# A change to a kernel

A Trainium2 kernel in raw Bass for eight cores. Each change is traced through the code before it is run; then its result is given, and at the end why.

## The inputs

From the reference program:

~~~python
kernel_name = 'mk_decoder_preln_d2_seqx_r8_15be74'
~~~

The reference program's inputs, by name, type and shape, before any split over the cores:

~~~text
x: float32 [4, 256, 256]
ctx_1024: float32 [4, 256, 128]
L0_attn_w_q: float32 [256, 256]
L0_attn_w_k: float32 [256, 256]
L0_attn_w_v: float32 [256, 256]
L0_attn_w_o: float32 [256, 256]
L0_xattn_in_proj_w: float32 [256, 128]
L0_xattn_conv_w: float32 [256, 1, 4]
L0_xattn_conv_b: float32 [256]
L0_xattn_x_proj_w: float32 [40, 256]
L0_xattn_dt_proj_w: float32 [256, 8]
L0_xattn_dt_proj_b: float32 [256]
L0_xattn_A_log: float32 [256, 16]
L0_xattn_D: float32 [256]
L0_ffn_c_fc: float32 [256, 1024]
L0_ffn_c_proj: float32 [256, 1024]
L1_attn_key: float32 [2, 256, 256]
L1_attn_value: float32 [2, 256, 256]
L1_attn_Wqkv: float32 [768, 256]
L1_attn_Wproj: float32 [256, 256]
L1_attn_bproj: float32 [256]
L1_xattn_Wq: float32 [256, 2048]
L1_xattn_Wk: float32 [128, 2048]
L1_xattn_Wv: float32 [128, 2048]
L1_xattn_Wo: float32 [2048, 256]
L1_xattn_gq: float32 [128]
L1_xattn_gk: float32 [128]
L1_ffn_wg: float32 [32, 256]
L1_ffn_w1: float32 [32, 256, 96]
L1_ffn_v1: float32 [32, 256, 96]
L1_ffn_w2: float32 [32, 96, 256]
~~~

## The kernel

This version passes the check below. Parts that the changes do not touch are left out, as marked.

~~~python
from contextlib import ExitStack
import concourse.bass as bass
from concourse import mybir
F32 = mybir.dt.float32
BF16 = mybir.dt.bfloat16
I32 = mybir.dt.int32
F32R = mybir.dt.float32r
ALU = mybir.AluOpType
ACT = mybir.ActivationFunctionType
AX = mybir.AxisListType
P = 128
B, S, D = 4, 256, 256
T = B * S // P
KD = D // P
TOK = B * S
CD = 128
H, HD = 16, 16
NS, DR, TAPS = 16, 8, 4
CSEG = S + TAPS - 1
F = 1024
KF = F // P
NCORES = 8
OH = H // B
OW = OH * HD
WAC = 3 * OW
XH, XD = 16, 128
XW = XH * XD
E, EF, TOPK = 32, 96, 8
GE = 4
NG = E // GE
GW = GE * EF
GT = GW // P
EPS = 1e-5
SBANKS = (0, 1)
DECAY_BANKS = (3, 6)
PAIRS = P // (2 * HD)
WO_BANKS = (4, 5, 0, 1)
GATED_BANKS = (0, 1, 4, 5)
CONTEXT_BANKS = ((6, 7), (2, 3))
# ... lines 40 to 45 stand in the diff
ROOT_FACTOR = ROOT_PART ** 5 * 3 / 8
NEG = -1e30
CPC = TAPS + 3 + NS
CREDIT = 4
class Own:
    def __init__(self, eng, sem):
        self.eng, self.sem, self.n = eng, sem, 0
    def __call__(self, ins):
        ins.then_inc(self.sem, 1)
        self.n += 1
        self.eng.wait_ge(self.sem, self.n)
def decoder(nc, a, out, b_scratch):
    with ExitStack() as ctx:
        def sb(name, shape, dt=F32):
# ... lines 60 to 76 left out
        mv = sb("mv", [P, T, 2])
        nv = sb("nv", [P, T])
        ny = sb("ny", [P, T])
        nt = sb("nt", [P, T])
# ... lines 81 to 83 left out
        QK = sb("QK", [P, 2, KD, TOK])
        QT, KT = QK[:, 0], QK[:, 1]
        ATTN = sb("ATTN", [P, 4224])
        V = ATTN[:, 0:2176].rearrange("p (t h d) -> p t h d", t=T, h=H)
# ... lines 88 to 91 left out
        rden = sb("rden", [P, 2, H])
# ... lines 93 to 102 left out
        CTXP = sb("CTXP", [P, B * CSEG])
        CTX = CTXP.rearrange("p (b l) -> p b l", b=B)
        CF = sb("CF", [P, KD, F])
        CPT = sb("CPT", [P, KF, D], BF16)
# ... lines 107 to 117 left out
        Y = sb("Y", [P, KD, TOK])
# ... lines 119 to 125 left out
        QS = CPT[:].rearrange("p k n -> p (k n)").bitcast(F32)[:, 0:B * P].rearrange("p (b q) -> p b q", b=B)
        ATO = sb("ATO", [P, B * OH, HD])
# ... lines 128 to 130 left out
        rdo = sb("rdo", [P, B * OH])
        VV = ATTN[:, 0:2 * XW].rearrange("p (t n) -> p t n", t=2)
        WKV = QK[:].rearrange("p a k n -> p (a k n)").rearrange("p (w n) -> p w n", w=2)
        KTC = QK[:].rearrange("p a k n -> p (a k n)").rearrange("p (h s) -> p h s", h=XH)
# ... lines 135 to 137 left out
        QO = X[:].rearrange("p t e -> p (t e)").rearrange("p (h b q) -> p h b q", h=OH, b=B)
# ... lines 139 to 156 left out
        CP = shared("CP", [P, KF, D])
# ... lines 158 to 163 left out
        inw = shared("inw", [P, KD, CD])
# ... lines 165 to 179 left out
        CFR = shared("CFR", [P, KD, F], F32R)
# ... lines 181 to 193 left out
        W2 = [w.rearrange("p (i e) -> p i e", e=D) for w in (W2A[:], CF[:].rearrange("p k n -> p (k n)"), KRAW[1])]
        together = (("inw", "pch_xpw"), ("own", "dtw"), ("wa", "wp", "bp", "gqk_wg"), ("we5", "we6"), ("w2_1", "w2_2"))
        group = {n: g for g in together for n in g}
        first = {n: group.get(n, (n,))[0] for n in a}
        whole = {n: 16 * len(group.get(n, (n,))) for n in a}
        load_sems = {n: sem(f"load_{n}") for n in a if first[n] == n}
        load = {n: load_sems[first[n]] for n in a}
# ... lines 201 to 204 left out
        def ev(name):
            if name not in names:
                names[name] = sem(name)
            return names[name]
# ... lines 209 to 213 left out
        def _(sp):
            def get(name, dst):
                sp.dma_start(dst, a[name]).then_inc(load[name], 16)
            get("inw", inw[:])
            get("pch_xpw", pch_xpw[:])
            get("x", X[:])
            get("ctxT", CTX[:, :, TAPS - 1:])
            get("w0", W0.rearrange("p k n -> p (k n)").rearrange("p (j k o) -> p j k o", j=4, k=KD))
            get("own", own_[:])
            get("dtw", dtw[3 * 2 * NS:, :])
            get("cf", CF[:])
            get("cp", CP[:])
            get("wa", WA[:])
            get("wp", WP[:])
            get("bp", bp[:])
            get("gqk_wg", gqk_wg[:])
            sp.wait_ge(ev("xd"), 2)
            sp.dma_start(b_scratch, XR[0:NS, :]).then_inc(ev("b_saved"), 16)
            sp.wait_ge(ev("b_saved"), 16)
            for n in range(NS):
                if n == 1:
                    sp.wait_ge(ev("dt_sum"), KD)
                if n >= len(BROWS):
# ... lines 237 to 244 stand in the diff
            get("wo", WO)
            sp.wait_ge(ev("pj_mm"), T)
            get("we4", WE[4])
            sp.wait_ge(ev("xn_t"), 8)
            get("we5", WE[5])
            get("we6", WE[6])
            sp.wait_ge(ev("kv_mm3"), 2)
            sp.wait_ge(ev("q_mm3"), 2)
            for g in range(4):
                get("we%d" % g, WE[g])
            get("w2_0", W2[0])
            sp.wait_ge(ev("s_mm3"), 8)
            get("we7", WE[7])
            sp.wait_ge(ev("kt_mm"), XH // 2)
            get("w2_1", W2[1])
            get("w2_2", W2[2])
            for name in load:
                sp.wait_ge(load[name], whole[name])
            sp.wait_ge(ev("x_final"), 1)
            sp.dma_start(out, XO[:]).then_inc(ev("stored"), 16)
            sp.wait_ge(ev("stored"), 16)
        @block.gpsimd
        def _(pool):
            own = Own(pool, own_p)
            pool.sem_inc(ev("y_acc"), CREDIT)
# ... lines 270 to 286 left out
            pool.wait_ge(load["inw"], whole["inw"])
            pool.wait_ge(load["pch_xpw"], whole["pch_xpw"])
# ... lines 289 to 294 left out
            def root(n, y, v):
                pool.wait_ge(ev("var"), n)
                pool.tensor_tensor(y, v, mhalf[:, 0:v.shape[-1]], ALU.pow).then_inc(ev("root"), 1)
            own(pool.memset(BC[:], 0.0))
            own(pool.tensor_tensor(comb[:], identf[:, 0:2 * NS], identf[:, 2 * NS:4 * NS], ALU.add))
            own(pool.tensor_tensor(comb[:], comb[:], identf[:, 4 * NS:6 * NS], ALU.add))
# ... lines 301 to 304 left out
            for j in range(4):
                pool.tensor_scalar(T2f[:, j * KD * D:(j + 1) * KD * D], W0f[:, j * KD * D:(j + 1) * KD * D],
                                   sw[:, j:j + 1], MAGIC, ALU.mult, ALU.add).then_inc(ev("w0_scaled"), 1)
# ... lines 308 to 313 left out
            for j in range(4):
                pool.tensor_scalar(W0T[:, j].rearrange("p k o -> p (k o)"), T2f[:, j * KD * D:(j + 1) * KD * D], -MAGIC,
                                   1.0, ALU.add, ALU.mult).then_inc(ev("w0t"), 1)
            pool.wait_ge(load["own"], whole["own"])
            for c in range(2):
                cs = slice(c * 512, c * 512 + 512)
# ... lines 320 to 328 left out
            def scan_inputs(m):
                n, half = m // 2, slice(m % 2 * 512, m % 2 * 512 + 512)
                pool.wait_ge(ev("b_row%d" % (n % len(BROWS))), 16 * (n // len(BROWS) + 1))
                if m >= 2:
                    pool.wait_ge(ev("scan"), CREDIT + 2 * (m - 2) + KD)
                pool.tensor_tensor(DBU[m % 2], DTU[:, :, half],
                                   BROWS[n % len(BROWS)][:, half].unsqueeze(1).broadcast_to([P, KD, 512]), ALU.mult
                                   ).then_inc(ev("dbu"), 1)
            def sum_states(m):
                pool.wait_ge(ev("cm"), CREDIT + m + 1)
                pool.wait_ge(ev("y_acc"), CREDIT + m)
                ys = Y[:, :, m % 2 * 512:m % 2 * 512 + 512]
                pool.tensor_tensor(ys, ys, PROD[:, m % 2].rearrange("p (k b) l -> p k (b l)", k=KD), ALU.add
                                   ).then_inc(ev("y_acc"), 1)
            pool.wait_ge(ev("dt_sum"), KD)
            half = slice(TOK // 2, TOK)
            pool.tensor_tensor(DTU[:, 0, half], DT[:, 0, half], U[:, 0, half], ALU.mult).then_inc(ev("dt_ready"), 1)
# ... lines 346 to 354 left out
            lo, hi = slice(0, T // 2), slice(T // 2, T)
            root(1, ny[:, lo], nv[:, lo])
            root(2, ny[:, hi], nv[:, hi])
            root(3, ny[:, lo], nv[:, lo])
            root(4, ny[:, hi], nv[:, hi])
            for i in range(T):
# ... lines 361 to 364 left out
                pool.tensor_scalar(QZ[:, i % 2, :], SQ[:, i % 2, :], -MAGIC, 1.0, ALU.add, ALU.mult
                                   ).then_inc(ev("qz"), 1)
                pool.wait_ge(ev("norm_root"), 1)
                t, q = i // 4, i % 4
                keys = KRAW[t][:, q * 512:q * 512 + 512].rearrange("p (h d) -> p h d", h=4)
                norms = rk[:, t * XH + 4 * q:t * XH + 4 * q + 4].unsqueeze(2).broadcast_to([P, 4, XD])
                pool.tensor_tensor(keys, keys, norms, ALU.mult).then_inc(ev("kn"), 1)
                if i == 5:
                    pool.wait_ge(ev("w_hi"), 1)
                    pool.tensor_tensor(WA2[1][:], WA[:], WA2[0][:].bitcast(F32), ALU.subtract).then_inc(ev("w_lo"), 1)
            root(5, ny[:, lo], nv[:, lo])
            root(6, ny[:, hi], nv[:, hi])
            root(7, ny[:, 0:1], nv[:, 0:1])
            root(8, ny[:, 0:1], nv[:, 0:1])
        @block.scalar
# ... lines 380 to 385 stand in the diff
            act.wait_ge(load["w0"], whole["w0"])
            for j in range(4):
                act.activation(U.rearrange("p k n -> p (k n)")[:, j * KD * D:(j + 1) * KD * D],
                               W0f[:, j * KD * D:(j + 1) * KD * D],
                               ACT.Abs, accum_out=absW[:, j:j + 1]).then_inc(ev("abs_w"), 1)
            act.wait_ge(ev("abs_w"), 4)
            act.wait_ge(load["cf"], whole["cf"])
            act.activation(U.rearrange("p k n -> p (k n)"), CF[:].rearrange("p k n -> p (k n)"), ACT.Abs,
                           accum_out=absW[:, 4:5]).then_inc(ev("abs_w"), 1)
            act.wait_ge(ev("abs_w"), 5)
            act.wait_ge(load["cp"], whole["cp"])
            act.activation(U.rearrange("p k n -> p (k n)"), CP[:].rearrange("p k n -> p (k n)"), ACT.Abs,
                           accum_out=absW[:, 5:6]).then_inc(ev("abs_w"), 1)
            act.wait_ge(ev("abs_w"), 6)
            for c in range(2):
                for k in range(KD):
                    act.wait_ge(ev("conv_mm"), 2 * c + k + 1)
                    act.activation(U[:, k, c * 512:c * 512 + 512], bank[4 + 2 * c + k][:], ACT.Silu,
# ... lines 404 to 410 left out
                for k in range(KD):
                    act.wait_ge(ev("dt_mm"), 2 * c + k + 1)
                    act.activation(T1[:, k, c * 512:c * 512 + 512], bank[5 + 2 * c - k][:], ACT.Abs,
                                   bias=pch[:, k, TAPS + 2:TAPS + 3]).then_inc(ev("dt_abs"), 1)
            act.wait_ge(ev("xq"), T)
            x_rows(0)
            act.wait_ge(ev("xq_t"), 1)
            act.activation(XQT[:, 0, :], bank[0][:].bitcast(BF16), ACT.Copy).then_inc(ev("xqt"), 1)
            x_rows(1)
            magnitudes(0)
            for c in range(2):
                act.wait_ge(ev("sbc_mm"), c + 1)
                act.activation(SBC[:, c * 512:c * 512 + 512], bank[2 + c][:], ACT.Copy).then_inc(ev("sbc"), 1)
# ... lines 424 to 429 stand in the diff
                act.wait_ge(ev("qk_mm0"), 4 + i + 1)
# ... lines 431 to 438 stand in the diff
                    t = 2 * i + j
                    ins = act.activation(V[:, t, :, 0:HD], bank[2 + i][:, j * D:(j + 1) * D].rearrange(
                        "p (h d) -> p h d", h=H), ACT.Copy, scale=co[:, t:t + 1])
                ins.then_inc(ev("v_out0"), 1)
            def exponentials(b, u):
                g, nk = H * b + u, 1 + u % 2
                act.wait_ge(ev("mx0"), g + 1)
                act.wait_ge(ev("t_mm0"), CREDIT + g - 1)
                sbank = bank[SBANKS[u % len(SBANKS)]]
                for j in range(2):
                    ins = act.activation(PR[:, u % 2, j, 0:nk * P], sbank[:, j * S:j * S + nk * P], ACT.Exp,
                                         bias=mx[:, u % 4, j:j + 1])
                ins.then_inc(ev("exp0"), 1)
            def probs_out(b, u):
                g, nk = H * b + u, 1 + u % 2
                act.wait_ge(ev("t_mm0"), CREDIT + g + 1)
                act.wait_ge(ev("o_mm0"), CREDIT + g - 1)
                act.activation(PT[:, u % 2, :, 0:nk, :], bank[2][:].rearrange(
                    "p (j k q) -> p j k q", j=2, k=2)[:, :, 0:nk, :], ACT.Copy).then_inc(ev("pt0"), 1)
            def decay(m):
                half = slice(m % 2 * 512, m % 2 * 512 + 512)
                for k in range(KD):
                    act.wait_ge(ev("scan"), CREDIT + 2 * m + k - 1)
                    act.activation(DECAY[k][:].rearrange("p (b l) -> p b l", b=2)[:, :, 1:],
                                   DT[:, k, half].rearrange("p (b l) -> p b l", b=2)[:, :, 1:],
                                   ACT.Exp, scale=A2[:, k, m // 2:m // 2 + 1]).then_inc(ev("da"), 1)
# ... lines 465 to 471 left out
            def key_rows(n):
                b, hp = n // (H // 2), n % (H // 2)
                if n % (H // 2 * 2) == 0:
                    act.wait_ge(ev("k_out"), 2 + b)
                if n >= PAIRS:
                    act.wait_ge(ev("s_mm0"), CREDIT + 2 * (n - PAIRS) + 2)
                act.activation(KM[:, hp % PAIRS, :], KT[:, hp // PAIRS, b * S:(b + 1) * S], ACT.Copy,
                               scale=own_[:, 8 + hp % PAIRS:9 + hp % PAIRS]).then_inc(ev("km"), 1)
            key_rows(0)
            key_rows(1)
            act.wait_ge(ev("a_neg"), 1)
            act.wait_ge(ev("dt_ready"), 2)
            decay(0)
            for g in range(H * B):
                exponentials(g // H, g % H)
                if g >= 1:
                    probs_out((g - 1) // H, (g - 1) % H)
                if g % 2 == 0 and g // 2 + 2 < H // 2 * B:
                    key_rows(g // 2 + 2)
                if g % 2 == 0 and g:
# ... lines 492 to 498 stand in the diff
                               ).then_inc(ev("ck_out"), 1)
                act.wait_ge(ev("ck_out"), u + 1)
                for j in range(4):
                    h = 4 * q + j
                    ins = act.activation(sqj[:, j % 2, j // 2 * XD:(j // 2 + 1) * XD], KRAW[t][:, h * XD:(h + 1) * XD],
# ... lines 504 to 521 stand in the diff
                act.wait_ge(ev("ln1"), half + 1)
# ... lines 523 to 532 stand in the diff
                    act.wait_ge(ev("xn_t"), 4 * (L - 2) + n + 1)
                    act.activation(XN2[0][:, n % 2, n // 2 * 512:n // 2 * 512 + 512], bank[XN_BANKS[L][n]][:], ACT.Copy
                                   ).then_inc(ev("xn_hi"), 1)
            act.wait_ge(ev("gated"), B)
            for u in range(4, 7):
                context(u)
            high(2, 0)
            context(7)
            for i in range(T + 2):
                if i == 3:
                    act.wait_ge(load["wa"], whole["wa"])
                    act.activation(WA2[0][:], WA[:], ACT.Copy).then_inc(ev("w_hi"), 1)
                if i < T:
                    act.wait_ge(ev("fc_mm"), i + 1)
                    if i >= 2:
                        act.wait_ge(ev("qz"), i - 1)
                    for c in range(2):
                        ins = act.activation(RL[:, i % 2, c * 512:c * 512 + 512], bank[2 * (i % 2) + c][:], ACT.Relu,
                                             scale=swi[:, 4:5])
                    ins.then_inc(ev("relu"), 1)
                    act.wait_ge(ev("relu"), i + 1)
                    act.activation(SQ[:, i % 2, :], RL[:, i % 2, :], ACT.Square).then_inc(ev("square"), 1)
                    if i == 0:
                        high(2, 1)
                if i >= 2:
                    t = i - 2
                    act.wait_ge(ev("qz_t"), t + 1)
                    if t >= 2:
# ... lines 561 to 566 stand in the diff
                act.activation(KTC[:, 2 * p:2 * p + 2, :].rearrange("p h s -> p (h s)"), bank[KT_BANKS[p]][:], ACT.Copy,
                               scale=g2[:]).then_inc(ev("kt_out"), 1)
            high(3, 0)
            for p in range(XH // 4):
                cross_keys_out(p)
            high(3, 1)
            for c in range(2):
                act.wait_ge(ev("kv_mm3"), c + 1)
                act.activation(KV3[:, c * 512:c * 512 + 512], bank[4 + c][:], ACT.Copy).then_inc(ev("kv_out3"), 1)
            def own_exp(u):
                act.wait_ge(ev("mx3"), u + 1)
                if u >= 2:
                    act.wait_ge(ev("t_mm3"), u - 1)
                for j in range(2):
                    ins = act.activation(PR[:, u % 2, j, :], bank[1 + u % 3][:, j * S:(j + 1) * S], ACT.Exp,
# ... lines 582 to 604 left out
            def cross_exp(p):
# ... lines 606 to 608 left out
                for j in range(2):
                    h = 2 * p + j
                    ins = act.activation(PR[:, p % 2, j, :], bank[(2, 3, 0)[p % 3]][:, j * S:(j + 1) * S], ACT.Exp,
# ... lines 612 to 617 left out
                act.activation(PT[:, p % 2], bank[4 + p % 2][:].rearrange("p (j k q) -> p j k q", j=2, k=2), ACT.Copy
                               ).then_inc(ev("cross_pt"), 1)
            def cross_heads_out(p):
                act.wait_ge(ev("cross_o_mm"), p + 1)
                if p >= 2:
                    act.wait_ge(ev("cross_y_mm"), p - 1)
                act.activation(OT[:, p % 2].rearrange("p j q -> p (j q)"), bank[6 + p % 2][:, 0:2 * P], ACT.Copy
                               ).then_inc(ev("cross_ot"), 1)
            for p in range(XH // 2 + 2):
                if p < XH // 2:
                    cross_exp(p)
                if 1 <= p <= XH // 2:
                    cross_probs_out(p - 1)
                if p >= 2:
# ... lines 632 to 637 stand in the diff
                    act.wait_ge(ev("moe_h"), g - 1)
                act.activation(SG[:, g % 2, :], bank[2 + 2 * (g % 2)][:, 0:GW], ACT.Silu).then_inc(ev("moe_sg"), 1)
            def hidden_out(g):
                act.wait_ge(ev("moe_t_mm"), g + 1)
                if g >= 2:
                    act.wait_ge(ev("moe_y_mm"), g - 1)
                act.activation(HT3[:, g % 2, :], bank[6 + g % 2][:, 0:GW], ACT.Copy).then_inc(ev("moe_ht"), 1)
            for g in range(NG + 1):
                if g < NG:
                    silu(g)
                if g >= 1:
                    hidden_out(g - 1)
        @block.vector
        def _(dve):
            own = Own(dve, own_v)
            def inverse_root(src, mul, add, out_scale, v, y, t, i):
                c = (ROOT_FACTOR * out_scale) ** -2
                own(dve.tensor_scalar(v, src, mul * c, add * c, ALU.mult, ALU.add))
                own(dve.tensor_scalar(i, v.bitcast(I32), 1, None, ALU.arith_shift_right))
                own(dve.tensor_scalar(y.bitcast(I32), i, -1.0, float(ROOT_BITS), ALU.mult, ALU.add))
                own(dve.tensor_tensor(t, y, y, ALU.mult))
                own(dve.scalar_tensor_tensor(t, t, -1.0, v, ALU.mult, ALU.mult))
                own(dve.scalar_tensor_tensor(y, t, ROOT_STEP1, y, ALU.add, ALU.mult))
                own(dve.tensor_tensor(t, y, y, ALU.mult))
                own(dve.scalar_tensor_tensor(t, t, -1.0, v, ALU.mult, ALU.mult))
                own(dve.scalar_tensor_tensor(t, t, ROOT_STEP2[0], t, ALU.add, ALU.mult))
                return dve.scalar_tensor_tensor(y, t, ROOT_STEP2[1], y, ALU.add, ALU.mult)
            def sums(tiles):
                for t in tiles:
                    ins = dve.bn_stats(stats[:, t, :], X[:, t, :])
                own(ins)
                for t in tiles:
                    ins = dve.bn_aggr(mv[:, t, :], stats[:, t, :])
                own(ins)
            def variance(n, v, src):
                dve.tensor_scalar(v, src, EPS, None, ALU.add).then_inc(ev("var"), 1)
                dve.wait_ge(ev("root"), n)
            def deviations(n, tiles):
                ts = slice(tiles[0], tiles[-1] + 1)
                variance(n, nv[:, ts], mv[:, ts, 1])
            def normalise(event, tiles):
                for t in tiles:
                    dve.tensor_scalar(XN[:, t, :], X[:, t, :], mv[:, t, 0:1], ny[:, t:t + 1], ALU.subtract, ALU.mult
                                      ).then_inc(ev(event), 1)
            halves = (range(T // 2), range(T // 2, T))
            def quantise(src):
                own(dve.tensor_reduce(am[:], src[:], AX.X, ALU.max, apply_absolute_value=True))
                own(dve.tensor_scalar(am[:], am[:], EPS, None, ALU.max))
# ... lines 686 to 688 left out
                for t in range(T):
                    ins = dve.tensor_scalar(src[:, t, :], src[:, t, :], sx[:, t:t + 1], MAGIC, ALU.mult, ALU.add)
# ... lines 691 to 697 left out
            for name in ("cm", "scan", "on0"):
                dve.sem_inc(ev(name), CREDIT)
            dve.wait_ge(load["x"], whole["x"])
            sums(range(T))
            own(inverse_root(mv[:, :, 1], 1.0, EPS, 1.0, nv[:], ny[:], nt[:], ni[:]))
            normalise("ln0", range(T))
            dve.wait_ge(ev("mean_mm"), 1)
            own(dve.tensor_scalar(swi[:, 0:4], bank[2][:, 0:4], 1.0 / (D * D), EPS, ALU.mult, ALU.max))
# ... lines 706 to 708 left out
            dve.wait_ge(load["own"], whole["own"])
# ... lines 710 to 714 left out
            def queries(i):
                dve.wait_ge(ev("qk_mm0"), i + 1)
                cs = slice(i // 2 * 512, i // 2 * 512 + 512)
                dve.scalar_tensor_tensor(QT[:, i % 2, cs], bank[i][:], cq[:, 0:1], SBC[:, cs], ALU.mult, ALU.mult
                                         ).then_inc(ev("q_raw"), 1)
            def b_and_c(c):
                cs = slice(c * 512, c * 512 + 512)
                dve.wait_ge(ev("xd"), c + 1)
                own(dve.tensor_copy(BCH[:, cs], XR[0:3 * 2 * NS, cs]))
                own(dve.scalar_tensor_tensor(BCF[:, cs], BCH[:, cs], cpart[:, 0:1], XR[0:3 * 2 * NS, cs],
                                             ALU.mult, ALU.add))
                own(dve.tensor_copy(BCH[:, cs], BCF[:, cs]))
                dve.scalar_tensor_tensor(BC[0:3 * 2 * NS, cs], BCH[:, cs], cpart[:, 1:2], BCF[:, cs], ALU.mult, ALU.add
                                         ).then_inc(ev("bc"), 1)
            def relu(c):
                for k in range(KD):
                    dve.wait_ge(ev("dt_abs"), 2 * c + k + 1)
                    dve.tensor_scalar(DT[:, k, c * 512:c * 512 + 512], bank[5 + 2 * c - k][:],
                                      pch[:, k, TAPS + 2:TAPS + 3], 0.0, ALU.add, ALU.max).then_inc(ev("dt_relu"), 1)
# ... lines 734 to 742 left out
            dve.tensor_scalar(T1, T2, 1.0, 1.0, ALU.add, ALU.subtract).then_inc(ev("dt_round"), 1)
# ... lines 744 to 750 left out
            for k in range(KD):
                ins = dve.tensor_tensor(DT[:, k], DT[:, k], T1[:, k], ALU.add)
            own(ins)
            for k in range(KD):
                dve.wait_ge(ev("dt_ln"), k + 1)
                dve.tensor_tensor(DT[:, k], DT[:, k], T3[:, k], ALU.add).then_inc(ev("dt_sum"), 1)
            dve.wait_ge(ev("dt_sum"), KD)
            half = slice(0, TOK // 2)
            dve.tensor_tensor(DTU[:, 0, half], DT[:, 0, half], U[:, 0, half], ALU.mult)
            dve.tensor_tensor(DTU[:, 1], DT[:, 1], U[:, 1], ALU.mult).then_inc(ev("dt_ready"), 1)
            def maxima(b, u):
                nk = 1 + u % 2
                sbank = bank[SBANKS[u % len(SBANKS)]]
                dve.wait_ge(ev("s_mm0"), CREDIT + H * b + u + 1)
                dve.tensor_reduce(mx[:, u % 4, :], sbank[:].rearrange("p (j k) -> p j k", j=2)[:, :, 0:nk * P],
                                  AX.X, ALU.max, negate=True).then_inc(ev("mx0"), 1)
            def scan(m):
                dve.wait_ge(ev("dbu"), m + 1)
                dve.wait_ge(ev("cm"), CREDIT + m)
                for k in range(KD):
                    dve.wait_ge(ev("da"), 2 * m + k + 1)
                    dve.tensor_tensor_scan(ST[:, k], DECAY[k][:], DBU[m % 2][:, k], 0.0, ALU.mult, ALU.add
                                           ).then_inc(ev("scan"), 1)
            def read_out(m):
                dve.wait_ge(ev("c_mm"), m + 1)
                dve.wait_ge(ev("scan"), CREDIT + 2 * m + KD)
                dve.wait_ge(ev("y_acc"), CREDIT + m - 1)
# ... lines 778 to 780 left out
            def attention_out(b, qt):
                dve.wait_ge(ev("o_mm0"), CREDIT + H * b + H - 1 + qt)
                if b == 0:
                    dve.wait_ge(ev("b_saved"), 16)
                o = bank[4 + qt][:, 0:H * (HD + 1)].rearrange("p (h d) -> p h d", h=H)
                own(dve.reciprocal(rden[:, qt], o[:, :, HD]))
                dve.tensor_tensor(ATT[:, 2 * b + qt, :].rearrange("p (h d) -> p h d", h=H), o[:, :, 0:HD],
                                  rden[:, qt].unsqueeze(2).broadcast_to([P, H, HD]), ALU.mult
                                  ).then_inc(ev("on0"), 1)
            def ahead(g):
                if g < H * B:
                    maxima(g // H, g % H)
            ahead(0)
            ahead(1)
            for m in range(2 * NS):
                ahead(2 * m + 2)
                scan(m)
                if m and 2 * m % H == 0:
                    attention_out(2 * m // H - 1, 0)
                ahead(2 * m + 3)
                read_out(m)
                if m and 2 * m % H == 0:
                    attention_out(2 * m // H - 1, 1)
            dve.wait_ge(ev("mean_mm"), 2)
            own(dve.tensor_scalar(swi[:, 4:6], bank[6][:, 4:6], 1.0 / (D * F), EPS, ALU.mult, ALU.max))
            dve.reciprocal(sw[:, 4:6], swi[:, 4:6]).then_inc(ev("scales"), 1)
            attention_out(B - 1, 0)
            attention_out(B - 1, 1)
            dve.wait_ge(ev("on0"), CREDIT + 2 * B)
# ... lines 810 to 815 stand in the diff
                    for j in range(2):
                        t = 2 * i + j
# ... lines 818 to 828 stand in the diff
            for b in range(B):
                dve.wait_ge(ev("sz"), 2 * b + 2)
                dve.tensor_tensor(gt[:, b], Y[:, :, b * S:(b + 1) * S], zs[:, b], ALU.mult
                                  ).then_inc(ev("gated"), 1)
            def add_gated(batches):
                for b in batches:
                    dve.wait_ge(ev("gated_t"), b + 1)
                    ins = dve.tensor_tensor(X[:, 2 * b:2 * b + 2, :], X[:, 2 * b:2 * b + 2, :],
                                            bank[GATED_BANKS[b]][:].rearrange("p (t e) -> p t e", t=2), ALU.add)
                own(ins)
            def low(L, half):
                for n in (2 * half, 2 * half + 1):
                    part = (slice(None), n % 2, slice(n // 2 * 512, n // 2 * 512 + 512))
                    dve.wait_ge(ev("xn_hi"), 4 * (L - 2) + n + 1)
                    dve.tensor_tensor(XN2[1][part], bank[XN_BANKS[L][n]][:], XN2[0][part].bitcast(F32), ALU.subtract
# ... lines 844 to 852 stand in the diff
            normalise("ln", halves[1])
            def root(src, out_scale, n, dst):
                inverse_root(src, 1.0 / XD, EPS, out_scale, src, dst, nwt[:, 0:n], nwi[:, 0:n]
                             ).then_inc(ev("norm_root"), 1)
            dve.wait_ge(load["gqk_wg"], whole["gqk_wg"])
            dve.tensor_tensor(g2[:], gqk[:, 0:1], gqk[:, 1:2], ALU.mult).then_inc(ev("g2"), 1)
            dve.wait_ge(ev("ssk"), 8)
            root(ssk[:], 1.0, 2 * XH, rk[:])
            for i in range(T + 3):
                if i < T:
                    dve.wait_ge(ev("relu"), i + 1)
                    own(dve.tensor_reduce(rm[:, i:i + 1], RL[:, i % 2, :], AX.X, ALU.max))
                    own(dve.tensor_scalar(rm[:, i:i + 1], rm[:, i:i + 1], rm[:, i:i + 1], EPS, ALU.mult, ALU.max))
                    own(dve.reciprocal(rx[:, i:i + 1], rm[:, i:i + 1]))
                    own(dve.tensor_scalar(rx[:, i:i + 1], rx[:, i:i + 1], 255.0, None, ALU.mult))
                    dve.wait_ge(ev("square"), i + 1)
                    dve.tensor_scalar(SQ[:, i % 2, :], SQ[:, i % 2, :], rx[:, i:i + 1], MAGIC, ALU.mult, ALU.add
# ... lines 870 to 872 left out
                if i >= 3:
                    t = i - 3
                    if i == T:
                        dve.wait_ge(ev("ffn_out"), T // 2)
                        sums(halves[0])
                    elif i == T + 1:
                        deviations(5, halves[0])
                    elif i == T + 2:
                        normalise("ln", halves[0])
                    dve.wait_ge(ev("qz"), t + 1)
                    dve.wait_ge(ev("pj_mm"), t + 1)
                    dve.scalar_tensor_tensor(X[:, t, :], bank[6 + t % 2][:, 0:D], co2[:, t:t + 1], X[:, t, :],
                                             ALU.mult, ALU.add).then_inc(ev("ffn_out"), 1)
            dve.wait_ge(ev("ffn_out"), T)
            sums(halves[1])
            low(3, 0)
            deviations(6, halves[1])
            normalise("ln", halves[1])
            dve.wait_ge(load["own"], whole["own"])
            own(dve.tensor_scalar(XO[:], X[:, 0, :], own_[:, 0:1], None, ALU.mult))
            dve.scalar_tensor_tensor(XO[:], X[:, 1, :], own_[:, 1:2], XO[:], ALU.mult, ALU.add).then_inc(ev("own_x"), 1)
            dve.wait_ge(ev("own_x"), 1)
            low(3, 1)
            def own_queries(c):
                dve.wait_ge(ev("q_mm3"), c + 1)
                q = bank[6 + c][:].rearrange("p (b h n) -> p b h n", b=2, h=2)
                dst = QS[:, 2 * c:2 * c + 2, :]
                own(dve.tensor_scalar(dst, q[:, :, 0, :], own_[:, 0:1], None, ALU.mult))
                own(dve.scalar_tensor_tensor(dst, q[:, :, 1, :], own_[:, 1:2], dst, ALU.mult, ALU.add))
                for h in range(OH):
                    dve.tensor_scalar(QO[:, h, 2 * c:2 * c + 2], dst, own_[:, 2 + h:3 + h], None, ALU.mult
# ... lines 904 to 917 left out
            o = bank[4][:, 0:B * OH * (HD + 1)].rearrange("p (h d) -> p h d", h=B * OH)
            own(dve.reciprocal(rdo[:], o[:, :, HD]))
            dve.tensor_tensor(ATO[:], o[:, :, 0:HD], rdo[:].unsqueeze(2).broadcast_to([P, B * OH, HD]), ALU.mult
# ... lines 921 to 924 left out
            own(dve.tensor_tensor(XO[:], XO[:], bank[1][:, 0:D], ALU.add))
            def own_layernorm(xt_bank, n):
                own(dve.bn_stats(stats[:, 0, :], XO[:]))
                own(dve.bn_aggr(mv[:, 0, :], stats[:, 0, :]))
                variance(6 + n, nv[:, 0:1], mv[:, 0, 1:2])
                dve.tensor_scalar(XNO[:], XO[:], mv[:, 0, 0:1], ny[:, 0:1], ALU.subtract, ALU.mult
# ... lines 931 to 934 left out
            def query_norms(c):
                heads = slice(c * XH // 2, (c + 1) * XH // 2)
                dve.wait_ge(ev("sq_mm"), 2 * c + 2)
                own(dve.tensor_copy(ssq[:, heads], bank[c][:, heads]))
                root(ssq[:, heads], float(XD) ** -0.5, XH // 2, rs[:, heads])
# ... lines 940 to 962 left out
            own(dve.tensor_tensor(XO[:], XO[:], bank[1][:, 0:D], ALU.add))
# ... lines 964 to 966 left out
            dve.tensor_scalar(GL[:], bank[1][:, 0:E], gm[:, 0:1], None, ALU.add).then_inc(ev("gate_sub"), 1)
            dve.wait_ge(ev("gate_exp"), 1)
            own(dve.tensor_reduce(gm[:, 0:1], GS[:], AX.X, ALU.add))
# ... lines 970 to 974 left out
            own(dve.tensor_reduce(gm[:, 1:2], GS[:], AX.X, ALU.add))
# ... lines 976 to 986 left out
            dve.tensor_tensor(XO[:], XO[:], bank[0][:, 0:D], ALU.add).then_inc(ev("x_final"), 1)
        @block.tensor
        def _(pe):
# ... lines 990 to 995 left out
            for name in ("s_mm0", "t_mm0", "o_mm0"):
                pe.sem_inc(ev(name), CREDIT)
            pe.wait_ge(consts, 1)
            def keep_clock(n, b):
                for _ in range(n):
                    mm(bank[b][:], identb[:], identb[:].unsqueeze(1).broadcast_to([P, 4, P]))
            for k in range(KD):
                keep_clock((8, 1)[k], 3)
# ... lines 1004 to 1007 left out
            keep_clock(3, 3)
            pe.wait_ge(load["ctxT"], whole["ctxT"])
# ... lines 1010 to 1052 left out
            pe.wait_ge(load["dtw"], whole["dtw"])
# ... lines 1054 to 1078 left out
            def scores(b, u):
# ... lines 1080 to 1082 left out
                pe.wait_ge(ev("km"), H // 2 * b + hp + 1)
                if b % 2 == 0 and u == 0:
                    pe.wait_ge(ev("q_out0"), 2 + b)
                pe.wait_ge(ev("exp0"), CREDIT + H * b + u - len(SBANKS) + 1)
# ... lines 1087 to 1091 left out
                ins.then_inc(ev("s_mm0"), 1)
            def transposes(b, u):
                nk = 1 + u % 2
                pe.wait_ge(ev("exp0"), CREDIT + H * b + u + 1)
                pe.wait_ge(ev("pt0"), CREDIT + H * b + u)
# ... lines 1097 to 1101 left out
            def values(b, u):
                hp, qt = u // 2, u % 2
                nk = 1 + qt
                pe.wait_ge(ev("pt0"), CREDIT + H * b + u + 1)
                if hp == 0:
                    pe.wait_ge(ev("on0"), CREDIT + 2 * b - 1 + qt)
# ... lines 1108 to 1112 left out
                ins.then_inc(ev("o_mm0"), 1)
            def c_rows(m):
                pe.wait_ge(ev("cm"), CREDIT + m)
# ... lines 1116 to 1120 left out
            keep_clock(12, 0)
            scores(0, 0)
            scores(0, 1)
            pe.wait_ge(ev("v_out0"), 4)
            keep_clock(12, 2)
            for g in range(H * B):
                if g + 2 < H * B:
                    scores((g + 2) // H, (g + 2) % H)
                transposes(g // H, g % H)
                if g >= 1:
                    values((g - 1) // H, (g - 1) % H)
                if g % 2 == 0 and g:
                    c_rows(g // 2)
            pe.wait_ge(ev("abs_w"), 6)
            pe.wait_ge(ev("scan"), CREDIT + 2 * KD * NS)
# ... lines 1136 to 1157 stand in the diff
                    t = 2 * i + j
                    for k in range(KD):
# ... lines 1160 to 1166 stand in the diff
                pe.wait_ge(ev("gated"), b + 1)
                for l in range(2):
                    for k in range(KD):
                        ins = pe.transpose(bank[GATED_BANKS[b]][:, l * D + k * P:l * D + (k + 1) * P],
                                           gt[:, b, k, l * P:(l + 1) * P], identf[:])
                ins.then_inc(ev("gated_t"), 1)
            def transpose_xn(L, half):
                for k in range(KD):
                    n = 2 * half + k
                    for t in range(4):
                        if k == 0:
                            pe.wait_ge(ev("ln"), T * (L - 2) + 4 * half + t + 1)
                        ins = pe.transpose(bank[XN_BANKS[L][n]][:, t * P:(t + 1) * P],
                                           XN[:, 4 * half + t, k * P:(k + 1) * P], identf[:])
# ... lines 1181 to 1184 left out
            for u in range(4, 7):
                context(u)
            transpose_xn(2, 0)
            context(7)
            pe.wait_ge(ev("ck_out"), 7)
            keep_clock(8, 6)
            pe.wait_ge(ev("ffn_w"), 2)
            for i in range(T + 3):
                if i < T:
# ... lines 1194 to 1197 left out
                    for c in range(2):
                        for k in range(KD):
                            for j in range(2):
                                ins = mm(bank[2 * (i % 2) + c][:], XN2[j][:, k, i * P:(i + 1) * P],
                                         CFR[:, k, c * 512:c * 512 + 512], k + j == 0, k + j == KD)
# ... lines 1203 to 1215 left out
                if i >= 3:
# ... lines 1217 to 1222 left out
                    for k in range(KF):
                        ins = mm(bank[6 + t % 2][:, 0:D], HT[:, t % 2, k, :], CPT[:, k, :], k == 0, k == KF - 1)
# ... lines 1225 to 1242 left out
            for c in range(2):
                split_ready(3, 4 * c)
                for name, first, cols in (("kv_mm3", 4, slice(OW, 3 * OW)), ("q_mm3", 6, slice(0, 2 * OW))):
# ... lines 1246 to 1300 left out
            pe.wait_ge(load["wp"], whole["wp"])
# ... lines 1302 to 1315 left out
            pe.wait_ge(load["wq"], whole["wq"])
# ... lines 1317 to 1379 left out
            pe.wait_ge(load["wo"], whole["wo"])
# ... lines 1381 to 1389 left out
            keep_clock(14, 4)
            own_transpose(2, bank[0])
            pe.wait_ge(load["gqk_wg"], whole["gqk_wg"])
# ... lines 1393 to 1395 left out
            def gate_up(g):
                pe.wait_ge(load["we%d" % g], whole["we%d" % g])
# ... lines 1398 to 1410 left out
            def down(g):
                pe.wait_ge(ev("moe_ht"), g + 1)
                for j in range(GT):
                    i = GT * g + j
                    if i % 8 == 0:
                        pe.wait_ge(load["w2_%d" % (i // 8)], whole["w2_%d" % (i // 8)])
# ... lines 1417 to 1426 left out
                if g >= 1:
                    down(g - 1)
def kernel(**inputs):
    import numpy as np
    import concourse.bacc as bacc
    from concourse.bass_utils import run_bass_kernel_spmd
    v = {k: np.asarray(x) for k, x in inputs.items()}
    def rows(w, tiles):
        return w.reshape(tiles, P, -1).transpose(1, 0, 2)
    w0 = np.stack([rows(v["L0_attn_w_" + j].T, KD) for j in "qkvo"], axis=1)
    chan = np.concatenate([v["L0_xattn_conv_w"][:, 0, :], v["L0_xattn_conv_b"][:, None], v["L0_xattn_D"][:, None],
                           v["L0_xattn_dt_proj_b"][:, None], v["L0_xattn_A_log"]], axis=1)
    xp = v["L0_xattn_x_proj_w"].T
# ... lines 1440 to 1445 stand in the diff
        "pch_xpw": rows(np.concatenate([chan] + 3 * [xp[:, DR:]] + [xp[:, :DR]], axis=1), KD),
        "dtw": v["L0_xattn_dt_proj_w"].T,
        "cf": rows(v["L0_ffn_c_fc"], KD),
        "cp": rows(v["L0_ffn_c_proj"].T, KF),
        "bp": v["L1_attn_bproj"][None, :],
# ... lines 1451 to 1457 stand in the diff
    shared |= {"w2_%d" % i: w2[i] for i in range(3)}
    shared = {n: np.ascontiguousarray(x) for n, x in shared.items()}
    wqkv = v["L1_attn_Wqkv"].reshape(OH, B, 3, HD, D)
    wproj = v["L1_attn_Wproj"].T.reshape(B, OW, D)
    row = np.arange(P)
    pairs = (row[:, None] // (2 * HD) == np.arange(PAIRS)).astype(np.float32)
    cores = []
    for core in range(NCORES):
        batch, half = divmod(core, 2)
        order = [(batch + i) % B for i in range(B)]
        wq, wk, wv = (wqkv[:, batch, j].reshape(OW, D).T for j in range(3))
        own = np.zeros((P, 8), np.float32)
        own[:, half] = 1
# ... lines 1471 to 1474 left out
        cores.append({
            "x": rows(v["x"][order].reshape(TOK, D), T),
            "ctxT": v["ctx_1024"][order].transpose(2, 0, 1),
            "wa": rows(np.concatenate([wq, wk, wv], axis=1), KD),
            "wp": rows(wproj[order].reshape(D, D), KD),
            "own": np.concatenate([own, pairs], axis=1),
        })
    cores = [shared | {n: np.ascontiguousarray(x) for n, x in c.items()} for c in cores]
# ... lines 1483 to 1490 left out
    return np.concatenate([r.results[c]["out_dram"] for c in range(NCORES)]).reshape(B, S, D)
~~~

## The check

Each version is built for the chip and then run in the instruction-level simulator with its race detector on. The run must end, and the outputs must be finite and agree with the reference within bounds. A version can fail by a data race, a semaphore race, a deadlock, NaN or inf, wrong values, a read of memory that it has not written, or a refusal by the build. The simulator fills memory that was never written with NaN and refuses most reads of bytes that still belong to an earlier tile.

## Change 1, to the kernel above

~~~diff
--- before.py
+++ after.py
@@ -40,6 +40,7 @@
 KT_BANKS = (4, 5, 4, 5, 2, 3, 2, 3)
 XN_BANKS = {2: (0, 1, 6, 7), 3: (0, 1, 2, 3)}
 MAGIC = 1.5 * 2.0 ** 23
+UNITS = ((0, 0), (0, 2), (1, 0), (1, 2), (0, 1), (0, 3), (1, 1), (1, 3))
 ROOT_BITS = 0x5F1FFFF9
 ROOT_STEP1, ROOT_PART = 2.38924456, 0.703952253
 ROOT_STEP2 = (10 / (3 * ROOT_PART ** 2), 5 / ROOT_PART ** 4)
@@ -237,8 +238,10 @@
                     sp.wait_ge(ev("dbu"), 2 * (n - len(BROWS)) + 2)
                 sp.dma_start(BROWS[n % len(BROWS)], b_scratch[n:n + 1, :].broadcast_to([P, TOK])
                              ).then_inc(ev("b_row%d" % (n % len(BROWS))), 16)
-            sp.wait_ge(ev("s_mm0"), CREDIT + 16 * B)
-            get("wkv", WKV)
+            parts = QK[:].rearrange("p a k (b n) -> p (a k) b n", b=B)
+            for name, batches in (("wkv_a", slice(0, B - 1)), ("wkv_b", slice(B - 1, B))):
+                sp.wait_ge(ev("s_mm0"), CREDIT + H * batches.stop)
+                get(name, parts[:, :, batches, :])
             sp.wait_ge(ev("gated_t"), B)
             get("wq", WQ[:])
             sp.wait_ge(ev("qz"), T)
@@ -380,6 +383,7 @@
         def _(act):
             for name in ("exp0", "pt0"):
                 act.sem_inc(ev(name), CREDIT)
+            act.preload_act_table(ACT.Silu)
             for k in range(KD):
                 act.wait_ge(ev("tap_t"), k + 1)
                 act.activation(TAPT[:, k].rearrange("p j n -> p (j n)"), bank[k][:], ACT.Copy).then_inc(ev("tapt"), 1)
@@ -424,6 +428,7 @@
             magnitudes(1)
             act.wait_ge(ev("dt_abs"), 4)
             act.wait_ge(ev("w0t"), 4)
+            act.preload_act_table(ACT.Exp)
             act.activation(T2, T1, ACT.Exp, scale=-1.0).then_inc(ev("dt_exp"), 1)
             act.activation(A2[:], pch[:, :, TAPS + 3:], ACT.Exp).then_inc(ev("a_exp"), 1)
             for i in range(4):
@@ -431,8 +436,10 @@
                 act.activation(KT[:, i % 2, i // 2 * 512:i // 2 * 512 + 512], bank[i][:], ACT.Copy, scale=swi[:, 1:2]
                                ).then_inc(ev("k_raw"), 1)
             act.wait_ge(ev("dt_exp"), 1)
+            act.preload_act_table(ACT.Ln)
             for k in range(KD):
                 act.activation(T3[:, k, :], T2[:, k, :], ACT.Ln, bias=onesf[:, 0:1]).then_inc(ev("dt_ln"), 1)
+            act.preload_act_table(ACT.Exp)
             def values_out(i):
                 act.wait_ge(ev("v_mm0"), i + 1)
                 for j in range(2):
@@ -492,7 +499,7 @@
                     decay(g // 2)
             probs_out(B - 1, H - 1)
             def context(u):
-                t, q = u // 4, u % 4
+                t, q = UNITS[u]
                 act.wait_ge(ev("cv_mm"), u + 1)
                 act.activation(VV[:, t, q * 512:q * 512 + 512], bank[CONTEXT_BANKS[u % 2][1]][:], ACT.Copy)
                 act.activation(KRAW[t][:, q * 512:q * 512 + 512], bank[CONTEXT_BANKS[u % 2][0]][:], ACT.Copy
@@ -504,18 +511,22 @@
                                          ACT.Square, accum_out=ssk[:, t * XH + h:t * XH + h + 1])
                 ins.then_inc(ev("ssk"), 1)
                 act.wait_ge(ev("ssk"), u + 1)
+            act.preload_act_table(ACT.Silu)
+            act.wait_ge(ev("o_mm0"), CREDIT + 16 * B)
+            context(0)
             act.wait_ge(ev("scales"), 2)
             for raw, j in ((CP, 5), (CF, 4)):
                 act.activation(raw[:], raw[:], ACT.Copy, scale=sw[:, j:j + 1], bias=MAGIC).then_inc(ev("ffn_scaled"), 1)
-            act.wait_ge(ev("o_mm0"), CREDIT + 16 * B)
-            context(0)
             act.wait_ge(ev("xq_t"), 3)
             act.activation(XQT[:, 0, :], bank[0][:].bitcast(BF16), ACT.Copy).then_inc(ev("xqt"), 1)
-            for n, (raw, dst) in enumerate(((CP, CPT), (CF, CFR))):
+            context(1)
+            def ternary(n):
+                raw, dst = ((CP, CPT), (CF, CFR))[n]
                 act.wait_ge(ev("ffn_scaled"), n + 1)
                 if n == 1:
                     act.wait_ge(ev("ffn_w"), 1)
                 act.activation(dst[:], raw[:], ACT.Sign, bias=minus_magic[:]).then_inc(ev("ffn_w"), 1)
+            ternary(0)
             def gates(half):
                 if half == 0:
                     act.wait_ge(ev("y_acc"), CREDIT + 32)
@@ -523,10 +534,10 @@
                 for t in range(half * T // 2, (half + 1) * T // 2):
                     act.activation(T2.rearrange("p k n -> p (k n)")[:, t * D:(t + 1) * D], X[:, t, :], ACT.Silu,
                                    scale=ny[:, t:t + 1], bias=nt[:, t:t + 1]).then_inc(ev("sz"), 1)
-            context(1)
             gates(0)
+            ternary(1)
+            gates(1)
             context(2)
-            gates(1)
             context(3)
             def high(L, half):
                 for n in (2 * half, 2 * half + 1):
@@ -561,6 +572,7 @@
                         act.wait_ge(ev("pj_mm"), t - 1)
                     act.activation(HT[:, t % 2].rearrange("p k n -> p (k n)"), bank[4 + t % 2][:].bitcast(BF16),
                                    ACT.Copy).then_inc(ev("ht"), 1)
+            act.preload_act_table(ACT.Exp)
             act.wait_ge(ev("g2"), 1)
             def cross_keys_out(p):
                 act.wait_ge(ev("kt_mm"), p + 1)
@@ -632,6 +644,7 @@
                     cross_heads_out(p - 2)
             act.wait_ge(ev("gate_sub"), 1)
             act.activation(GS[:], GL[:], ACT.Exp).then_inc(ev("gate_exp"), 1)
+            act.preload_act_table(ACT.Silu)
             def silu(g):
                 act.wait_ge(ev("moe_gu_mm"), g + 1)
                 if g >= 2:
@@ -810,6 +823,11 @@
             quantise(ATT)
             own(dve.tensor_scalar(co[:], si[:], swi[:, 3:4], None, ALU.mult))
             xqt_high(4)
+            def shift_rows(half, tiles):
+                ts = slice(tiles[0], tiles[-1] + 1)
+                dve.wait_ge(ev("root"), half + 1)
+                dve.scalar_tensor_tensor(nt[:, ts], mv[:, ts, 0], -1.0, ny[:, ts], ALU.mult, ALU.mult
+                                         ).then_inc(ev("ln1"), 1)
             for tiles in halves:
                 for i in range(tiles[0] // 2, tiles[-1] // 2 + 1):
                     dve.wait_ge(ev("wo_mm"), i + 1)
@@ -818,11 +836,13 @@
                         ins = dve.scalar_tensor_tensor(X[:, t, :], bank[WO_BANKS[i]][:, j * D:(j + 1) * D],
                                                        co[:, t:t + 1], X[:, t, :], ALU.mult, ALU.add)
                 own(ins)
+                if tiles[0]:
+                    shift_rows(0, halves[0])
                 sums(tiles)
-                deviations(1 + tiles[0] // (T // 2), tiles)
                 ts = slice(tiles[0], tiles[-1] + 1)
-                dve.scalar_tensor_tensor(nt[:, ts], mv[:, ts, 0], -1.0, ny[:, ts], ALU.mult, ALU.mult
-                                         ).then_inc(ev("ln1"), 1)
+                dve.tensor_scalar(nv[:, ts], mv[:, ts, 1], EPS, None, ALU.add).then_inc(ev("var"), 1)
+                if tiles[0]:
+                    shift_rows(1, halves[1])
             zs = T2.rearrange("p k n -> p (k n)").rearrange("p (b k l) -> p b k l", b=B, k=KD)
             gt = T1.rearrange("p k n -> p (k n)").rearrange("p (b k l) -> p b k l", b=B, k=KD)
             dve.wait_ge(ev("y_acc"), CREDIT + 32)
@@ -844,9 +864,10 @@
                                       ).then_inc(ev("xn_lo"), 1)
             add_gated(range(B // 2))
             sums(halves[0])
-            deviations(3, halves[0])
+            dve.tensor_scalar(nv[:, 0:T // 2], mv[:, 0:T // 2, 1], EPS, None, ALU.add).then_inc(ev("var"), 1)
+            add_gated(range(B // 2, B))
+            dve.wait_ge(ev("root"), 3)
             normalise("ln", halves[0])
-            add_gated(range(B // 2, B))
             sums(halves[1])
             deviations(4, halves[1])
             low(2, 0)
@@ -1136,22 +1157,25 @@
             mm(bank[6][:, 4:6], onesf[:], absW[:, 4:6]).then_inc(ev("mean_mm"), 1)
             values(B - 1, H - 1)
             def context(u):
-                t, q = u // 4, u % 4
+                t, q = UNITS[u]
                 if u == 0:
+                    pe.wait_ge(load["wkv_a"], whole["wkv_a"])
                     pe.wait_ge(ev("scales"), 2)
                     pe.wait_ge(ev("cm"), CREDIT + 32)
                 elif u > 1:
                     pe.wait_ge(ev("ck_out"), u - 1)
+                if u == 4:
+                    pe.wait_ge(load["wkv_b"], whole["wkv_b"])
                 rows = CTX[:, 0, TAPS - 1 + t * P:TAPS - 1 + (t + 1) * P]
                 for w in range(2):
                     ins = mm(bank[CONTEXT_BANKS[u % 2][w]][:], rows, WKV[:, w, q * 512:q * 512 + 512])
                 ins.then_inc(ev("cv_mm"), 1)
-            pe.wait_ge(load["wkv"], whole["wkv"])
             context(0)
             pe.wait_ge(ev("pt0"), CREDIT + H * B)
-            keep_clock(5, 2)
+            context(1)
+            keep_clock(5, 0)
             transpose_xq(T)
-            keep_clock(4, 2)
+            keep_clock(4, 4)
             pe.wait_ge(ev("xqt"), 4)
             for i in range(4):
                 for j in range(2):
@@ -1160,7 +1184,7 @@
                         ins = mm(bank[WO_BANKS[i]][:, j * D:(j + 1) * D], XQT[:, k, t * P:(t + 1) * P], W0T[:, 3, k, :],
                                  k == 0, k == KD - 1)
                 ins.then_inc(ev("wo_mm"), 1)
-            for u in range(1, 4):
+            for u in range(2, 4):
                 context(u)
             gt = T1.rearrange("p k n -> p (k n)").rearrange("p (b k l) -> p b k l", b=B, k=KD)
             for b in range(B):
@@ -1440,6 +1464,7 @@
     w13 = np.stack([v["L1_ffn_" + j].transpose(1, 0, 2).reshape(KD, P, NG, GW) for j in ("w1", "v1")])
     we = w13.transpose(3, 2, 0, 1, 4)
     w2 = v["L1_ffn_w2"].reshape(3, NG * GT // 3, P, D).transpose(0, 2, 1, 3)
+    wkv = np.stack([v["L1_xattn_Wk"], v["L1_xattn_Wv"]], axis=1).reshape(CD, 2 * KD, B, -1)
     shared = {
         "w0": w0,
         "inw": rows(v["L0_xattn_in_proj_w"], KD),
@@ -1451,7 +1476,8 @@
         "gqk_wg": np.concatenate([v["L1_xattn_gq"][:, None], v["L1_xattn_gk"][:, None],
                                   rows(v["L1_ffn_wg"].T, KD).reshape(P, KD * E)], axis=1),
         "wq": rows(v["L1_xattn_Wq"], KD),
-        "wkv": np.stack([v["L1_xattn_Wk"], v["L1_xattn_Wv"]], axis=1),
+        "wkv_a": wkv[:, :, 0:B - 1],
+        "wkv_b": wkv[:, :, B - 1:],
         "wo": v["L1_xattn_Wo"].reshape(XH, XD, D).transpose(1, 0, 2),
     }
     shared |= {"we%d" % g: we[g] for g in range(NG)}
~~~

### Trace

1. The diff, hunk by hunk.
- `UNITS` gives a new (t, q) order for the eight context units.
- SP: `wkv` becomes `wkv_a` (batches 0..2 of QK) and `wkv_b` (batch 3), gated at `s_mm0` 52 and 68.
- ACT: `preload_act_table` at several points.
- ACT: `context` uses `UNITS`. `context(0)` moves before the scaling of CP and CF, and `context(1)` before the ternaries. `ternary(1)` moves after `gates(0)`, and `context(2)` after `gates(1)`.
- DVE: `shift_rows` splits the `var`/`root` exchange and touches nv, ny, nt and `ln1`. `add_gated` of batches 2, 3 moves ahead of `root` 3.
- PE: the wkv waits go inside `context`. `context(1)` goes before `transpose_xq`. `keep_clock` uses banks 0 and 4.
- Host: `wkv_a` and `wkv_b` arrays.

2. Shape and content of the split load. QK is [P, 2, 2, 1024], and `parts` is [P, 4, 4, 256]. `wkv_a` takes [P, 4, 3, 256] and the host gives `wkv[:, :, 0:B - 1]` from [128, 4, 4, 256], the same shape. WKV column c of weight w lies in block (2w + c//1024), batch part (c%1024)//256. Unit q=0 uses c 0..511, batches 0, 1. q=2 uses c 1024..1535, batches 0, 1 of the next block. q=1 and q=3 use batches 2, 3. `UNITS[0:4]` has only q 0 and 2, all inside `wkv_a`. `UNITS[4:]` has q 1 and 3, after `if u == 4: pe.wait_ge(load["wkv_b"], ...)`. Every column has landed before it is read.

3. Does `wkv_a` overwrite live queries or keys? `s_mm0` >= 4 + 16*3 = 52 means that all 48 units of batches 0..2 finished. `key_rows` reads `KT[:, hp // PAIRS, b * S:(b + 1) * S]`; for batch 3 that is columns 768..1023 of each block, outside `wkv_a`. Units of batch 2 wait for `q_out0` 4 and, through `km`, for `k_out` 4, so both 512-column halves are already written. The exact query slice of a score is left out, but the waits are per batch pair. `wkv_b` waits for 68, after the last score. No overlap appears here.

4. Load bookkeeping. `load_sems` is built from `a`, and `wkv_a` and `wkv_b` are in no `together` group, so each of the two gets its own semaphore and `whole` = 16. The final loop over `load` covers both. The printed lines add one semaphore net; a total cannot be formed.

5. PE banks. `context(0)` writes banks 6, 7 after `scales` 2 and `cm` 36. `scales` closes DVE's read of `bank[6][:, 4:6]`. `cm` 36 follows the scans, which read DECAY in banks 3 and 6. `context(1)` now writes banks 2, 3 after `pt0` 68, which is the last ACT read of bank 2; bank 3 is free by the `cm` wait. `keep_clock(5, 0)` writes bank 0: its last readers were DVE `maxima` and ACT `exponentials`, and `pt0` 68 follows both, since the exponential waits for `mx0` and its own copy follows it. `keep_clock(4, 4)` writes bank 4, last read by `attention_out(B - 1, 0)`. `transpose_xq(T)` must consume the quantised ATT, made after `on0` reached 4 + 8. The XQ wait itself is in left-out lines, but the data dependence requires it. The banks hold.

6. Could PE and ACT deadlock? PE: context 0, context 1, `transpose_xq`, wo, context 2 (`ck_out` 1), context 3 (`ck_out` 2), gated transposes, context 4 (`ck_out` 3). ACT: context 0, scaling, XQT copy, context 1, `ternary(0)`, `gates(0)`, `ternary(1)`, `gates(1)`, context 2, context 3, then wait `gated` 4. PE's context 3 needs only ACT's context 1. `gates(0)` needs `ln1` 1, which DVE now gives after `wo_mm` 4; PE reaches that without any gate. `gated` needs `sz` 8 and no ACT work after `gates(1)`. Context 7 waits for `ck_out` 6, given by ACT context 5. No cycle. Bank reuse for unit u waits for the `ck_out` of unit u-2, whose copy follows the VV copy on a strict FIFO.

7. `shift_rows`. First half: `sums`, then nv[0:4] with `var` 1. Second half: X tiles updated, `shift_rows(0)` waits for `root` 1 and gives `ln1` 1; `sums` of tiles 4..7 touches other mv columns; `var` 2; `root` 2; `ln1` 2. Pool runs `root(1)` on lo and `root(2)` on hi, matching. Is ny[0:4] overwritten by `root(3)` while `gates(0)` reads it? `var` 3 comes after `gated_t` 2, which needs `gated`, which needs `sz`; DVE has moreover passed the wait for `sz` 8, so the gate reads ended. nv[0:4] is rewritten only after `root` 1. X tiles 0..3 were closed by `own(ins)` before `ln1` 1. Sound.

8. Late DVE block. `var` 3, then `add_gated(2, 3)` on X tiles 4..7, then `root` 3, then `normalise` of tiles 0..3. `mv` for tiles 0..3 is intact, and `sums(halves[1])` follows the gated add and its `own`. `deviations(4)` matches `root(4)`. `ln` still counts tiles 0..3 before 4..7, as `transpose_xn` expects.

9. Ternaries. `ternary(1)` waits for `ffn_scaled` 2 and `ffn_w` 1, so the order CPT then CFR is kept. It precedes `gates(1)`, so `gated_t` 4, which gates the `wq` load, still implies that CF and CP were read. PE still waits for `ffn_w` 2 before the FFN.

10. VV in the new order. V is `ATTN[:, 0:2176]`; every value product ended by ACT's wait for `o_mm0` 68. Unit 2 is (1, 0): VV columns 2048..2559, which may touch ATT if that is the tail of ATTN. Its last use feeds the wo products, and ACT reaches context 2 only after `ln1` 2, after `wo_mm` 4. That closes.

11. KRAW in the new order. KRAW[1] was first written at unit 4, behind `act.wait_ge(ev("gated"), B)`; now units 2 and 3 write its q=0 and q=2 parts before that wait. Does KRAW[1] share bytes with Y or T2, which the gated product reads? Its declaration is left out. Before context 2, ACT has passed `y_acc` 36 and both gates, so all scan-time buffers are dead; only Y, T1 and T2 would be at risk. KRAW[0] columns 1024..1535 are written at unit 1, before ACT's own `y_acc` wait; the same caveat applies to PROD and Y. No printed line shows an overlap.

12. Consumers of the permuted units. `ssk` is indexed by t and h, and `root(ssk...)` waits for `ssk` 8. Pool scales keys after `norm_root` 1. None depends on the unit order.

13. Table preloads only name Silu, Exp and Ln ahead of their uses and touch no tile. The Trainium skill's ScalarE page says that a back-end pass places a load before each activation that needs one, so a mismatch would cost time only.

14. Weighing. Step 11 holds the riskiest access: the early KRAW[1] write, closed by `ln1` 2 and `y_acc` 36 for everything except a hidden overlay with Y, T1 or T2. Most of the other new orders close on printed waits. The forecast is a pass, with a data race as the alternative.

Verdict before the run: it passes the check (chance of passing: 75 in 100).

### Result

The version failed with a data race.

~~~text
RaceCondition: Single-core race (core 0)
WRITE(Y) without proper synchronization with prior op READ(Y) which is DVE instruction #317, but this WRITE is only synchronized with DVE instructions through #316.
Prior Instruction I-2332 : DVE TensorTensor wait:S[sz]>=2 out=[dt.float32@da_mem_set:[[2048, 128], [1, 512]]] in=[dt.float32@Y_set:[[2048, 128], [1024, 2], [1, 256]], dt.float32@PROD_set:[[2048, 128], [1, 512]]] op=AluOpType.mult  update:S[gated]++1
Current Instruction I-1277 : ACT Activation out=[dt.float32@Y_set:[[2048, 128], [1, 512]]] in=[dt.float32@bank6_set:[[512, 128], [1, 512]], 0, 1, 0] func=ActivationFunctionType.Copy  update:S[ck_out]++1
~~~

## Trying a fix

Step 11 names this access: ACT I-1277 copies bank 6 into KRAW[1] at context(2), unit (1, 0), and the message resolves that destination to Y. DVE I-2332, the batch 0 gated product, still reads Y. ACT needs `gated` B before context(2), which also covers context(3); both come after `gates(1)`.

~~~diff
--- before.py
+++ after.py
@@ -538,4 +538,5 @@
             ternary(1)
             gates(1)
+            act.wait_ge(ev("gated"), B)
             context(2)
             context(3)
@@ -545,5 +546,4 @@
                     act.activation(XN2[0][:, n % 2, n // 2 * 512:n // 2 * 512 + 512], bank[XN_BANKS[L][n]][:], ACT.Copy
                                    ).then_inc(ev("xn_hi"), 1)
-            act.wait_ge(ev("gated"), B)
             for u in range(4, 7):
                 context(u)
~~~

`gated` 4 follows all four products that read Y, so both early writes to KRAW[1] come after them. The moved wait adds no cycle: the products need `y_acc` 36 and `sz` 8, both reached before it, and no PE context. PE's context(3) needs only `ck_out` 2. The remaining risk is a further hidden overlay, such as ATT under VV at unit 3, which `ln1` 2 likely closes, or a later fault masked by this one. Chance of passing: 86 in 100.

The patched version passed the check.

The pass confirms that waiting for `gated` 4 before units 2 and 3 cures the race without a deadlock; the patched version was not run on a chip. It keeps `UNITS` and the split load, but gives up overlap of those units' ACT copies and squares with the gated products. The VV copies need no such wait, and whether a count below 4 would do was not run. The forecast's ATT under VV guesses at left-out lines.

## Why change 1 failed

The rule is the detector's, from the message: a write must be ordered after an earlier read of the same bytes. `y_acc` 36 shows that Y is complete, not that it has been consumed, and ACT's own increments of `sz` only allow the reads to start. Before the change unit 4 was the first t = 1 unit, so `act.wait_ge(ev("gated"), B)` stood before every write to `KRAW[1]`.

The Trainium skill's overview calls unsynchronised concurrent access a real hazard, so a chip could read keys in place of Y. ACT's four Silu instructions in `gates(1)` probably give DVE time; how often it would go wrong is not run.

The trace in hindsight. Step 11 went wrong after asking the right question. It named Y as at risk and quoted `act.wait_ge(ev("gated"), B)`, which units 2 and 3 now precede, then ended with "No printed line shows an overlap". It treated the guard as incidental. The gated product reads Y and T2 and writes T1, while VV lies in ATTN, so the wait's place pointed to KRAW[1] sharing bytes with one of those operands. The declaration is left out, but that was evidence enough for a strong suspicion.

Step 14 rightly left an overlay with Y, T1 or T2 outside what `ln1` 2 and `y_acc` 36 close, but still forecast a pass. Step 6 checked the same sequence only for deadlock and bank reuse. Its finding that `gated` needs no ACT work after `gates(1)` holds, and it is why the patched version can wait there without a cycle.

To carry over. When units of work are permuted across a wait, list which buffer each unit writes on either side of it before and after. Treat a write that moves ahead of the wait as unguarded until another wait covers the last reads that the old one covered.
